# A change to a kernel

A Trainium2 kernel in raw Bass. Each change is traced through the code before it is run; then its result is given, and at the end why.

## The inputs

The reference program's inputs, by name, type and shape:

~~~text
x: float32 [4, 1024, 256]
cond_1024: float32 [4, 256]
ctx_1024: float32 [4, 77, 256]
L0_xcond_w_ada: float32 [256, 2304]
L0_xcond_b_ada: float32 [2304]
L0_xcond_w_qkv: float32 [256, 768]
L0_xcond_b_qkv: float32 [768]
L0_xcond_w_so: float32 [256, 256]
L0_xcond_b_so: float32 [256]
L0_xcond_w_q: float32 [256, 256]
L0_xcond_b_q: float32 [256]
L0_xcond_w_kv: float32 [256, 512]
L0_xcond_b_kv: float32 [512]
L0_xcond_w_co: float32 [256, 256]
L0_xcond_b_co: float32 [256]
L0_xcond_w_m1: float32 [256, 2048]
L0_xcond_b_m1: float32 [2048]
L0_xcond_w_m2: float32 [1024, 256]
L0_xcond_b_m2: float32 [256]
L1_xcond_Wq: float32 [256, 256]
L1_xcond_bq: float32 [256]
L1_xcond_Wkv: float32 [256, 512]
L1_xcond_bkv: float32 [512]
L1_xcond_Wp: float32 [256, 256]
L1_xcond_bp: float32 [256]
L1_xcond_Wss_q: float32 [256, 512]
L1_xcond_bss_q: float32 [512]
L1_xcond_Wss_kv: float32 [256, 512]
L1_xcond_bss_kv: float32 [512]
~~~

## The kernel

This version passes the check below. Parts that the changes do not touch are left out, as marked.

~~~python
from contextlib import ExitStack
import numpy as np
import concourse.bass as bass
from concourse import mybir
F32 = mybir.dt.float32
ALU = mybir.AluOpType
ACT = mybir.ActivationFunctionType
AX = mybir.AxisListType
BATCH, LEN, CH, HEADS, LC = 4, 1024, 256, 16, 77
P = 128
HD = CH // HEADS
KC = CH // P
HH = HEADS // KC
TPB = LEN // P
TILES = BATCH * TPB
SHIFT, TOPK, HID = 64, 16, 1024
HJ = HID // P
# ... lines 18 to 27 stand in the diff
COLS = [("mod_scale", 10), ("mod_shift", 10), ("bq_a", 2), ("bk_a", 2), ("bv_a", 2), ("bq_b", 2), ("bk_b", 2),
        ("bv_b", 2), ("bq_d", 2), ("bk_d", 2), ("bv_d", 2), ("bm1_a", HJ), ("bm1_b", HJ)]
COL = {}
for _name, _n in COLS:
    COL[_name] = sum(n for k, n in COLS[:len(COL)])
NCOLS = sum(n for _, n in COLS)
def block_kernel(nc, a, out):
    ctx = ExitStack()
    with ctx:
        def sb(name, shape, dt=F32, stack=ctx):
            return stack.enter_context(nc.sbuf_tensor(name, shape, dt))
        def sem(name):
            return ctx.enter_context(nc.semaphore(name))
        ps = ctx.enter_context(nc.psum_tensor("ps", [P, 8, 512], F32))
        PS = {s: ps[:, 2 * n:2 * n + 2, :] for n, s in enumerate("ABCD")}
        scratch = {s: nc.dram_tensor(f"v_flat_{s}", [BATCH, HEADS, LC, HD], F32, kind="Internal").ap() for s in "BD"}
        w_qkv = sb("w_qkv_sb", [P, KC, 3 * CH])
        w_so = sb("w_so_sb", [P, KC, CH])
        w_q = sb("w_q_sb", [P, KC, CH])
        w_co = sb("w_co_sb", [P, KC, CH])
        w_m1 = sb("w_m1_sb", [P, KC, 2 * HID])
        w_m2 = sb("w_m2_sb", [P, HJ, CH])
        w_qd = sb("w_qd_sb", [P, KC, CH])
        w_pd = sb("w_pd_sb", [P, KC, CH])
        cols = sb("cols_sb", [P, NCOLS])
        ident = sb("ident_sb", [P, P])
        mask4 = sb("mask4_sb", [P, 4])
        scaleT = sb("scaleT", [P, 10, BATCH])
        shiftT = sb("shiftT", [P, 10, BATCH])
        gate = sb("gate", [P, 3, BATCH, CH])
# ... lines 58 to 64 stand in the diff
        def work(s):
            X[s] = sb(f"x_{s}", [P, CH])
            XN[s] = sb(f"xn_{s}", [P, CH])
            XG[s] = sb(f"xg_{s}", [P, CH])
            HT[s] = sb(f"hT_{s}", [P, KC, P])
            TMP[s] = sb(f"tmp_{s}", [P, CH])
            ST[s] = sb(f"st_{s}", [P, 6])
# ... lines 72 to 85 stand in the diff
            else:
                PR[s] = sb(f"p_{s}", [P, NCH * P])
                PT[s] = sb(f"pT_{s}", [P, NCH, P])
# ... lines 89 to 95 stand in the diff
            rows = sb("rows_sb", [P, 6, CH], F32, early)
            condT = sb("condT_sb", [P, KC, BATCH], F32, early)
            scT = sb("scT", [P, KC, BATCH], F32, early)
            screp = sb("screp", [P, KC, BATCH, P], F32, early)
            w_kv, vn, vf = {}, {}, {}
# ... lines 101 to 107 stand in the diff
            ctxn = sb("ctx_sb", [LC, BATCH, CH], F32, early)
            cn = sb("ctx_norm", [LC, BATCH, CH], F32, early)
            kvT = sb("kvT", [P, KC, BATCH, LC], F32, early)
            cst = sb("ctx_st", [LC, BATCH, 6], F32, early)
# ... lines 112 to 118 stand in the diff
        R = sb("scores_left_B", [P, HEADS, LC])
        MX2 = sb("mx2_B", [P, HEADS, 8])
        work("C")
        SA = sb("silu_C", [P, HJ, P])
        G = sb("hidden_C", [P, HJ, P])
        work("D")
        attention_work("D", LC)
        Y = sb("y_D", [P, CH])
        ld = {n: sem(f"ld_{n}") for n in ("cond", "small", "mod_a", "mod", "gate", "rows", "qkv", "so",
                                             "b", "kv_b", "kv_d", "c", "d", "ctx", "bp")}
        silu_done, rep_done = sem("silu_done"), sem("rep_done")
        mod_ps, mod_done, gate_ps, gate_done, gb_done = (sem(n) for n in (
            "mod_ps", "mod_done", "gate_ps", "gate_done", "gb_done"))
        zeroed, pad_ok = sem("zeroed"), {s: sem(f"pad_ok_{s}") for s in "BD"}
# ... lines 133 to 139 stand in the diff
        stats = per_stage("stats")
        rstd = per_stage("rstd")
        xn_ok = per_stage("xn_ok")
        xg_ok = per_stage("xg_ok")
        h_ps = per_stage("h_ps")
        h_ok = per_stage("h_ok")
        q_ps = per_stage("q_ps", "ABD")
        q_ok = per_stage("q_ok", "ABD")
        kb_ok = per_stage("kb_ok", "ABD")
        s_ps = per_stage("s_ps", "ABD")
        s_rd = per_stage("s_rd", "ABD")
        mx_ok = per_stage("mx_ok", "AD")
        p_ok = per_stage("p_ok", "ABD")
        pt_ps = per_stage("pt_ps", "ABD")
# ... lines 154 to 161 stand in the diff
        top_ok = [sem(f"top_ok_{c}") for c in range(KC)]
        sm_ok = sem("sm_ok")
        e_ok = sem("e_ok")
        u_ps, sa_ok, g_ok = sem("u_ps"), sem("sa_ok"), sem("g_ok")
        y_out = sem("y_out")
        NEXT = {"A": "B", "B": "C", "C": "D"}
        LN = {"A": 0, "B": 1, "C": 2, "D": 3}
        EPS = {"A": EPS0, "B": EPS0, "C": EPS0, "D": EPS1}
        BQ = {"A": "bq_a", "B": "bq_b", "D": "bq_d"}
        BV = {"A": "bv_a", "B": "bv_b", "D": "bv_d"}
        GATE = {0: "C", 1: "B", 2: "C"}
        CV = {"B": "B", "D": "C"}
        WO = {"A": w_so, "B": w_co, "D": w_pd}
        def col(name, n=0):
            return cols[:, COL[name] + n:COL[name] + n + 1]
        def pick(view, t):
            return view[:, t // TPB, :]
        def mod_col(table, idx, t):
            return pick(table[:, idx, :].rearrange("p (b n) -> p b n", n=1), t)
# ... lines 181 to 184 left out
        def run(step, s, i, lag, *more):
            if 0 <= i - lag < TILES:
                step(s, i - lag, *more)
        def starts(i, lag):
            return i == lag
        def first(t):
            return t == 0
        def pairs_view(ap, c):
            return ap[:, c * HH * LC:(c + 1) * HH * LC].rearrange("p (h k) -> p h k", h=HH)
        def score_banks(s, c=None):
            return PS[s][:, :, 0:4 * LC]
        block = ctx.enter_context(nc.Block())
        @block.sync
        def _(sp):
            def load_weights(dst, src, s):
                sp.dma_start(dst, src).then_inc(ld[s], 16)
# ... lines 201 to 203 left out
            def halves(t):
                second = (t // TPB) * PER + (2 * t + 2) % PER
# ... lines 206 to 208 left out
            def load_x(t):
                if not first(t):
                    sp.wait_ge(xn_ok["A"], t)
                    sp.wait_ge(xg_ok["A"], t)
                for n, u in enumerate(halves(t)):
                    sp.dma_start(X["A"][n * SHIFT:(n + 1) * SHIFT, :], block_of(x_blocks, u)).then_inc(x_in["A"], 16)
            def store_y(t):
                sp.wait_ge(tmp_ok["D"], t + 1)
                for n, u in enumerate(halves(t)):
                    sp.dma_start(block_of(out_blocks, u), Y[n * SHIFT:(n + 1) * SHIFT, :]).then_inc(y_out, 16)
            load_weights(condT[:], a["condT"], "cond")
            load_weights(ident[:], a["ident"], "small")
            load_x(0)
            load_weights(w_mod[:, :, 0:4 * P], a["w_mod"][:, :, 0:4 * P], "mod_a")
            load_weights(cols[:], a["cols"], "small")
            load_weights(mask4[:], a["mask4"], "small")
            load_weights(w_qkv[:], a["w_qkv"], "qkv")
            for k in range(KC):
                load_weights(w_mod[:, k, 4 * P:20 * P], a["w_mod"][:, k, 4 * P:20 * P], "mod")
            load_weights(w_gate[:], a["w_gate"], "gate")
            load_weights(vmask[:], a["vmask"], "ctx")
            load_weights(ctxn[:], a["ctxn"], "ctx")
            load_weights(ctxT[:], a["ctxT"], "ctx")
# ... lines 232 to 252 stand in the diff
                    sp.dma_start(vf[s][:, b, 0:NCH - 1, 0:HD],
                                 flat[0:full].rearrange("(c p) d -> p c d", p=P)).then_inc(v_in[s], 16)
                    sp.dma_start(vf[s][0:TAIL, b, NCH - 1, 0:HD], flat[full:PAIRS]).then_inc(v_in[s], 16)
            def load(s, t):
                if not first(t):
# ... lines 258 to 267 left out
            sp.wait_ge(y_out, 32 * TILES)
        @block.gpsimd
        def _(pool):
            g = nc.gpsimd
            selfs = [0]
            def link(ins):
                selfs[0] += 1
# ... lines 275 to 289 stand in the diff
                                    ALU.mult).then_inc(gb_done, 1)
                pool.wait_ge(gb_done, 3)
                g.memset(PR["B"][:, PAIRS:NCH * P], 0.0).then_inc(pad_ok["B"], 1)
            def set_up_context_rstd():
                pool.wait_ge(cstat, 2 * BATCH)
                link(g.tensor_scalar(cve[:], cmv[:, :, 1], EPS1, None, ALU.add))
                g.tensor_tensor(crs[:], cve[:], half_neg[0:LC, :], ALU.pow).then_inc(crstd, 1)
# ... lines 297 to 306 stand in the diff
            def reciprocal_root(s, t):
                pool.wait_ge(stats[s], 2 * t + 2)
                g.tensor_tensor(VE[s][:], MV[s][:, 1:2], eps[:, LN[s] // 3:LN[s] // 3 + 1], ALU.add).then_inc(rstd[s], 1)
                pool.wait_ge(rstd[s], 2 * t + 1)
                g.tensor_tensor(RS[s][:], VE[s][:], half_neg[:, 0:1], ALU.pow).then_inc(rstd[s], 1)
            def gated_bias(s, t):
                if s == "A":
                    pool.wait_ge(x_in[s], 32 * t + 32)
                if s != "D" and not first(t):
                    pool.wait_ge(x_in[NEXT[s]], t)
                if s == "D":
# ... lines 318 to 324 stand in the diff
                    bias = pick(gate_b[:, LN[s]], t)
                    if s != "A":
                        pool.wait_ge(x_in[s], t + 1)
                g.tensor_tensor(XG[s][:], X[s][:], bias, ALU.add).then_inc(xg_ok[s], 1)
            def key_blocks(s, t):
                if first(t):
                    pool.wait_ge(ld["small"], 16 * 3)
                if s == "A":
                    pool.wait_ge(q_ok[s], t + 1)
                else:
                    pool.wait_ge(ck_done[s], 1)
                    if not first(t):
                        pool.wait_ge(s_ps[s], 2 * t)
                for c in range(KC):
# ... lines 339 to 341 left out
                    else:
                        keys = pick(kT[s][:, c], t)
                        n = LC
                    ins = g.tensor_tensor(KB[s][:, c], keys.unsqueeze(1).to_broadcast([P, 4, n]),
                                          mask4[:].unsqueeze(2).to_broadcast([P, 4, n]), ALU.mult)
                ins.then_inc(kb_ok[s], 1)
            def less_max(s, t, c):
                pool.wait_ge(top_ok[c], 4 * t + 1)
                g.tensor_tensor(pairs_view(PR["B"], c), S[:, c * HH:(c + 1) * HH, :],
                                MX["B"][:, c * HH:(c + 1) * HH, 0:1].to_broadcast([P, HH, LC]),
                                ALU.subtract).then_inc(sm_ok, 1)
            def residual(s, t):
# ... lines 354 to 356 left out
                if not first(t):
                    pool.wait_ge(xn_ok[nxt], t)
                    pool.wait_ge(xg_ok[nxt], t)
                g.tensor_tensor(X[nxt][:], XG[s][:], TMP[s][:], ALU.add).then_inc(x_in[nxt], 1)
# ... lines 361 to 386 left out
        def _(act):
            sc = nc.scalar
            def set_up_keys(s):
                act.wait_ge(ck_ps[s], 1)
                for c in range(KC):
                    ins = sc.activation(kT[s][:, c].rearrange("p b k -> p (b k)"), PS["D"][:, c, 0:BATCH * LC],
                                        ACT.Identity, bias=col(f"bk_{s.lower()}", c))
                ins.then_inc(ck_done[s], 1)
            def set_up_values(s):
                act.wait_ge(cv_ps[s], 1)
                sc.copy(vn[s][:].rearrange("k (m n) c -> k m (n c)", m=2), PS[CV[s]][0:LC]).then_inc(cv_done[s], 1)
            def set_up_context():
                act.wait_ge(ct_ps, 1)
                act.wait_ge(mod_done, 5)
                for c in range(KC):
                    for b in range(BATCH):
                        ins = sc.activation(kvT[:, c, b, :], PS["C"][:, c, b * LC:(b + 1) * LC], ACT.Identity,
                                            scale=scaleT[:, 8 + c, b:b + 1], bias=shiftT[:, 8 + c, b:b + 1])
                ins.then_inc(kv_hT, 1)
            def modulate(s, t):
                act.wait_ge(h_ps[s], t + 1)
                if first(t):
                    act.wait_ge(mod_done, LN[s] + 1)
                for c in range(KC):
                    ins = sc.activation(HT[s][:, c, :], PS[s][:, 1, c * P:(c + 1) * P], ACT.Identity,
                                        scale=mod_col(scaleT, 2 * LN[s] + c, t), bias=mod_col(shiftT, 2 * LN[s] + c, t))
                ins.then_inc(h_ok[s], 1)
            def queries(s, t):
                act.wait_ge(q_ps[s], t + 1)
                for c in range(KC):
                    ins = sc.activation(QT[s][:, c, :], PS[s][:, 0, c * P:(c + 1) * P], ACT.Identity, bias=col(BQ[s], c))
                if s == "A":
# ... lines 419 to 425 stand in the diff
                    act.wait_ge(s_rd[s], 2 * t + c + 1)
                    w = PR[s][:, c * HH:(c + 1) * HH, :]
                    sc.activation(w, w, ACT.Exp, scale=SCALE).then_inc(p_ok[s], 1)
                elif s == "B":
                    act.wait_ge(sm_ok, 2 * t + c + 1)
                    w = pairs_view(PR[s], c)
                    sc.activation(w, w, ACT.Exp, scale=SCALE).then_inc(e_ok, 1)
                else:
                    act.wait_ge(s_rd[s], 2 * t + c + 1)
                    w = pairs_view(PR[s], c)
                    sc.activation(w, w, ACT.Exp, scale=SCALE).then_inc(p_ok[s], 1)
            def copy_scores(s, t, c):
                act.wait_ge(s_ps["B"], 2 * t + c + 1)
                sc.copy(S[:, c * HH:(c + 1) * HH, :].rearrange("p (j h) k -> p j (h k)", j=2),
                        score_banks("B")).then_inc(s_rd["B"], 1)
            def weights_out(s, t, c):
                act.wait_ge(pt_ps[s], 2 * t + c + 1)
                if s == "A":
                    ins = sc.copy(PT[s][:, c * HH:(c + 1) * HH, :].rearrange("p (j h) q -> p j (h q)", j=2), PS[s])
                elif c == 0:
                    ins = sc.copy(PT[s][:, 0:4, :].rearrange("p c q -> p (c q)"), PS[s][:, 0, :])
                else:
# ... lines 448 to 458 stand in the diff
            def body(i):
                run(weights_out, "A", i, 1, 1)
# ... lines 461 to 468 stand in the diff
                run(modulate, "C", i, 2)
                run(exponentials, "D", i, 3, 1)
                run(weights_out, "D", i, 3, 0)
# ... lines 472 to 490 left out
                run(silu, "C", i, 2, 6)
                run(silu, "C", i, 2, 7)
                run(exponentials, "B", i, 1, 0)
# ... lines 494 to 500 stand in the diff
                run(modulate, "D", i, 2)
            act.wait_ge(ld["cond"], 16)
            sc.activation(scT[:], condT[:], ACT.Silu).then_inc(silu_done, 1)
            act.wait_ge(ld["small"], 16 * 3)
            iterate(body)
        @block.vector
        def _(dve):
            v = nc.vector
            def set_up_condition():
                dve.wait_ge(silu_done, 1)
                for c in range(KC):
                    ins = v.tensor_copy(screp[:, c], scT[:, c, :].unsqueeze(2).to_broadcast([P, BATCH, P]))
                ins.then_inc(rep_done, 1)
            def set_up_context_statistics():
                dve.wait_ge(ld["ctx"], 16 * 3)
# ... lines 516 to 520 left out
            def set_up_context():
                dve.wait_ge(crstd, 1)
                for b in range(BATCH):
                    ins = v.tensor_scalar(cn[:, b, :], ctxn[:, b, :], cmv[:, b, 0:1], crs[:, b:b + 1],
                                          ALU.subtract, ALU.mult)
                ins.then_inc(cnorm, 1)
            def set_up_modulation(ln):
                dve.wait_ge(mod_ps, ln + 1)
                if ln == 0:
                    dve.wait_ge(ld["small"], 16 * 3)
                mod = PS["D"][:, ln % 2, 0:16].rearrange("p (m i b) -> p m i b", m=2, b=BATCH)
                for m, (table, name) in enumerate(((scaleT, "mod_scale"), (shiftT, "mod_shift"))):
                    ins = v.scalar_tensor_tensor(
                        out=table[:, 2 * ln:2 * ln + 2, :], in0=mod[:, m], scalar=1.0 - m,
                        in1=cols[:, COL[name] + 2 * ln:COL[name] + 2 * ln + 2].unsqueeze(2).to_broadcast([P, KC, BATCH]),
                        op0=ALU.add, op1=ALU.add)
                ins.then_inc(mod_done, 1)
            def set_up_gate(n):
                dve.wait_ge(gate_ps, n + 1)
                if n == 0:
                    dve.wait_ge(ld["rows"], 16)
# ... lines 542 to 547 stand in the diff
                if not first(t):
                    dve.wait_ge(xn_ok[s], t)
                dve.wait_ge(stats[s], 2 * t + 1)
                v.bn_aggr(MV[s][:], ST[s][:]).then_inc(stats[s], 1)
            def normalise(s, t):
                dve.wait_ge(rstd[s], 2 * t + 2)
                if not first(t):
                    dve.wait_ge(h_ps[s], t)
                v.tensor_scalar(XN[s][:], X[s][:], MV[s][:, 0:1], RS[s][:], ALU.subtract, ALU.mult).then_inc(xn_ok[s], 1)
            def maxima(s, t, c):
                dve.wait_ge(s_ps[s], 2 * t + c + 1)
                view = (PS[s].rearrange("p j (h k) -> p j h k", h=4) if s == "A"
                        else score_banks(s).rearrange("p j (h k) -> p j h k", h=4))
                v.tensor_reduce(MX[s][:, c * HH:(c + 1) * HH, 0].rearrange("p (j h) -> p j h", j=2), view,
                                AX.X, ALU.max).then_inc(mx_ok[s], 1)
                dve.wait_ge(mx_ok[s], 2 * t + c + 1)
                w = PR[s][:, c * HH:(c + 1) * HH, :] if s == "A" else pairs_view(PR[s], c)
                n = P if s == "A" else LC
                v.tensor_tensor(w.rearrange("p (j h) k -> p j h k", j=2), view,
                                MX[s][:, c * HH:(c + 1) * HH, 0:1].rearrange("p (j h) o -> p j h o", j=2)
                                .to_broadcast([P, 2, 4, n]), ALU.subtract).then_inc(s_rd[s], 1)
            def select(s, t, c, step):
                if step == 0:
                    dve.wait_ge(s_rd["B"], 2 * t + c + 1)
                else:
                    dve.wait_ge(top_ok[c], 4 * t + step)
                for h in range(c * HH, (c + 1) * HH):
                    if step == 0:
                        ins = v.max(MX["B"][:, h, :], S[:, h, :])
                    elif step == 1:
                        ins = v.match_replace(R[:, h, :], MX["B"][:, h, :], S[:, h, :], LOW)
                    elif step == 2:
# ... lines 580 to 583 left out
            def keep_chosen(s, t, c):
                dve.wait_ge(top_ok[c], 4 * t + 4)
                dve.wait_ge(e_ok, 2 * t + c + 1)
                w = PR["B"][:, c * HH * LC:(c + 1) * HH * LC]
                v.scalar_tensor_tensor(out=w, in0=R[:, c * HH:(c + 1) * HH, :].rearrange("p h k -> p (h k)"), scalar=LOW,
# ... lines 589 to 602 stand in the diff
                        dve.wait_ge(y_out, 32 * t)
                    v.tensor_tensor(Y[:], y, XG[s][:], ALU.add).then_inc(tmp_ok[s], 1)
                    return
                if first(t):
# ... lines 607 to 609 left out
                v.tensor_tensor(TMP[s][:], y, pick(gate[:, LN[s]], t), ALU.mult).then_inc(tmp_ok[s], 1)
            def hidden(s, t, j):
                dve.wait_ge(sa_ok, HJ * t + j + 1)
                v.scalar_tensor_tensor(out=G[:, j, :], in0=PS["C"][:, j % 2, P:2 * P], scalar=col("bm1_b", j),
                                       in1=SA[:, j, :], op0=ALU.add, op1=ALU.mult).then_inc(g_ok, 1)
            def body(i):
                run(maxima, "A", i, 1, 1)
                if starts(i, 1):
# ... lines 618 to 623 stand in the diff
                run(normalise_output, "B", i, 2)
                run(gated, "D", i, 4)
                run(maxima, "D", i, 3, 0)
# ... lines 627 to 633 left out
                run(normalise, "B", i, 1)
                run(hidden, "C", i, 2, 0)
                run(hidden, "C", i, 2, 1)
# ... lines 637 to 642 stand in the diff
                    set_up_modulation(0)
                    set_up_modulation(1)
                    set_up_modulation(2)
# ... lines 646 to 661 left out
                    set_up_modulation(3)
                    set_up_gate(0)
                run(select, "B", i, 1, 1, 3)
# ... lines 665 to 671 stand in the diff
            mm = nc.tensor.matmul
            def set_up_modulation(ln):
                if ln == 0:
                    pe.wait_ge(silu_done, 1)
                    pe.wait_ge(ld["mod_a"], 16)
                elif ln == 1:
                    pe.wait_ge(ld["mod"], 32)
                if ln >= 2:
                    pe.wait_ge(mod_done, ln - 1)
                for i in range(4 * ln, 4 * ln + 4):
                    for c in range(KC):
                        ins = mm(PS["D"][:, ln % 2, i % 4 * BATCH:(i % 4 + 1) * BATCH], w_mod[:, c, i * P:(i + 1) * P], scT[:, c, :],
                                 start=(c == 0), stop=(c == KC - 1))
                ins.then_inc(mod_ps, 1)
            def set_up_gate(n):
                if n == 0:
                    pe.wait_ge(rep_done, 1)
                    pe.wait_ge(ld["gate"], 16)
                if n == 2:
                    pe.wait_ge(gate_done, 1)
                for b in range(BATCH):
                    for c in range(KC):
                        ins = mm(PS[GATE[n]][:, b // 2, (b % 2) * CH:(b % 2 + 1) * CH], screp[:, c, b, :],
                                 w_gate[:, c, n * CH:(n + 1) * CH], start=(c == 0), stop=(c == KC - 1))
                ins.then_inc(gate_ps, 1)
            def set_up_keys(s):
                if s == "B":
                    pe.wait_ge(mod_done, 5)
# ... lines 700 to 706 stand in the diff
                for c in range(KC):
                    for k in range(KC):
# ... lines 709 to 714 stand in the diff
                else:
                    pe.wait_ge(kv_hT, 1)
                src = ctxT if s == "B" else kvT
                for b in range(BATCH):
                    for k in range(KC):
                        ins = mm(PS[CV[s]][0:LC, b // 2, (b % 2) * CH:(b % 2 + 1) * CH], src[:, k, b, :],
                                 w_kv[s][:, k, CH:2 * CH], start=(k == 0), stop=(k == KC - 1))
                ins.then_inc(cv_ps[s], 1)
            def set_up_context():
                pe.wait_ge(gate_done, 3)
                pe.wait_ge(cnorm, 1)
                for c in range(KC):
                    for b in range(BATCH):
                        ins = nc.tensor.transpose(PS["C"][:, c, b * LC:(b + 1) * LC], cn[:, b, c * P:(c + 1) * P],
                                                  ident[0:LC, 0:LC])
                ins.then_inc(ct_ps, 1)
            def transpose_h(s, t):
                pe.wait_ge(xn_ok[s], t + 1)
                if first(t):
                    if s == "A":
                        pe.wait_ge(ld["small"], 16 * 3)
# ... lines 736 to 739 left out
                    else:
                        pe.wait_ge(ck_done["D"], 1)
                for c in range(KC):
                    ins = nc.tensor.transpose(PS[s][:, 1, c * P:(c + 1) * P], XN[s][:, c * P:(c + 1) * P], ident[:])
                ins.then_inc(h_ps[s], 1)
# ... lines 745 to 751 stand in the diff
                for c in range(4 if s == "A" else 2):
                    for k in range(KC):
                        ins = mm(PS[s][:, 0, c * P:(c + 1) * P], w[:, k, c * P:(c + 1) * P], HT[s][:, k, :],
                                 start=(k == 0), stop=(k == KC - 1))
                if s == "A":
                    for k in range(KC):
                        ins = mm(PS[s][:, 1, CH:2 * CH], HT[s][:, k, :], w[:, k, 2 * CH:3 * CH],
                                 start=(k == 0), stop=(k == KC - 1))
                ins.then_inc(q_ps[s], 1)
            def scores(s, t, c):
# ... lines 762 to 766 left out
                n = 4 * (P if s == "A" else LC)
                for j in range(2):
                    rows_ = slice(64 * j, 64 * j + 64)
                    ins = mm(PS[s][:, j, 0:n], QT[s][rows_, c, :], KB[s][rows_, c].rearrange("p h k -> p (h k)"),
                             start=True, stop=True)
                ins.then_inc(s_ps[s], 1)
            def transpose_p(s, t, c):
                if c == 0:
                    pe.wait_ge(s_rd[s], 2 * t + 2)
                    if s != "A" and first(t):
                        pe.wait_ge(pad_ok[s], 1)
                else:
                    pe.wait_ge(pt_ok[s], 2 * t + 1)
                pe.wait_ge(p_ok[s], 2 * t + c + 1)
                if s == "A":
                    for h in range(HH):
                        ins = nc.tensor.transpose(PS[s][:, h // 4, (h % 4) * P:(h % 4 + 1) * P],
                                                  PR[s][:, c * HH + h, :], ident[:])
                else:
                    for n in (range(4) if c == 0 else range(4, NCH)):
                        bank = 1 if 4 <= n < 8 else 0
# ... lines 788 to 820 stand in the diff
                    pe.wait_ge(h_ok["C"], t + 1)
                    if first(t):
                        pe.wait_ge(ld["c"], 32)
# ... lines 824 to 827 left out
                for half in range(2):
                    for k in range(KC):
                        m = half * HID + j * P
                        ins = mm(PS["C"][:, j % 2, half * P:(half + 1) * P], w_m1[:, k, m:m + P], HT["C"][:, k, :],
                                 start=(k == 0), stop=(k == KC - 1))
                ins.then_inc(u_ps, 1)
            def down(s, t, half):
                if half == 0:
                    pe.wait_ge(g_ok, HJ * t + HJ)
                for j in range(half * HJ // 2, (half + 1) * HJ // 2):
                    ins = mm(PS["C"][:, 0, 0:CH], G[:, j, :], w_m2[:, j, :], start=(j == 0), stop=(j == HJ - 1))
                if half == 1:
                    ins.then_inc(y_ps["C"], 1)
            def body(i):
# ... lines 842 to 847 left out
                    set_up_values("D")
                run(project_q, "A", i, 0)
                if starts(i, 0):
# ... lines 851 to 859 stand in the diff
                    set_up_gate(0)
                run(down, "C", i, 2, 0)
                run(transpose_p, "B", i, 1, 0)
                run(down, "C", i, 2, 1)
                run(scores, "A", i, 0, 1)
# ... lines 865 to 894 stand in the diff
                    set_up_values("B")
                run(transpose_p, "D", i, 2, 0)
                run(up, "C", i, 1, 0)
# ... lines 898 to 908 left out
def _chunks(w):
    return np.ascontiguousarray(w.reshape(-1, P, w.shape[-1]).transpose(1, 0, 2))
def _laid_out(i):
    n = {k: np.asarray(v) for k, v in i.items()}
    L0 = {k[9:]: v for k, v in n.items() if k.startswith("L0_xcond_")}
    L1 = {k[9:]: v for k, v in n.items() if k.startswith("L1_xcond_")}
    parts = lambda v, k: np.split(v, k, axis=-1)
    ada, bada = parts(L0["w_ada"], 9), parts(L0["b_ada"], 9)
    wq, bq = parts(L1["Wss_q"], 2), parts(L1["bss_q"], 2)
    wk, bk = parts(L1["Wss_kv"], 2), parts(L1["bss_kv"], 2)
    bqkv, bkv0, bkv1, bm1 = parts(L0["b_qkv"], 3), parts(L0["b_kv"], 2), parts(L1["bkv"], 2), parts(L0["b_m1"], 2)
    flat = np.concatenate([bada[1], bada[4], bada[7], bq[0], bk[0], bada[0], bada[3], bada[6], bq[1], bk[1],
# ... lines 921 to 927 stand in the diff
        "ctxT": np.ascontiguousarray(n["ctx_1024"].transpose(2, 0, 1).reshape(KC, P, BATCH, LC).transpose(1, 0, 2, 3)),
        "ctxn": np.ascontiguousarray(n["ctx_1024"].transpose(1, 0, 2)),
        "cols": np.ascontiguousarray(flat.reshape(-1, P).T),
        "rows": np.stack([bada[2], bada[5], bada[8], L0["b_so"], L0["b_co"], L0["b_m2"], L1["bp"]])[None],
        "w_mod": _chunks(np.concatenate([ada[1], ada[0], ada[4], ada[3], ada[7], ada[6], wq[0], wq[1], wk[0], wk[1]], 1)),
        "w_gate": _chunks(np.concatenate([ada[2], ada[5], ada[8]], 1)),
        "w_qkv": _chunks(L0["w_qkv"]), "w_so": _chunks(L0["w_so"]), "w_q": _chunks(L0["w_q"]),
        "w_kv": _chunks(L0["w_kv"]), "w_co": _chunks(L0["w_co"]), "w_m1": _chunks(L0["w_m1"]),
        "w_m2": _chunks(L0["w_m2"]), "Wq": _chunks(L1["Wq"]), "Wkv": _chunks(L1["Wkv"]), "Wp": _chunks(L1["Wp"]),
        "ident": np.eye(P, dtype=np.float32),
        "mask4": (np.arange(P)[:, None] % 64 // HD == np.arange(4)[None, :]).astype(np.float32),
        "vmask": ((pair < PAIRS) & (pair // LC == head)).astype(np.float32),
    }
def kernel(**inputs):
# ... lines 942 to 948 left out
    out = nc.dram_tensor("out_0", (BATCH, LEN, CH), F32, kind="ExternalOutput").ap()
# ... lines 950 to 952 left out
~~~

## The check

Each version is built for the chip and then run in the instruction-level simulator with its race detector on. The run must end, and the outputs must be finite and agree with the reference within bounds. A version can fail by a data race, a semaphore race, a deadlock, NaN or inf, wrong values, a read of memory that it has not written, or a refusal by the build. The simulator fills memory that was never written with NaN and refuses most reads of bytes that still belong to an earlier tile.

## Change 1, to the kernel above

~~~diff
--- before.py
+++ after.py
@@ -18,10 +18,10 @@
 PAIRS = HEADS * LC
 NCH = -(-PAIRS // P)
 TAIL = PAIRS - (NCH - 1) * P
-V1 = HD + 1
-H0 = [P * c // LC for c in range(NCH)]
-NH = [min(P * c + P - 1, PAIRS - 1) // LC - H0[c] + 1 for c in range(NCH)]
-NHM = max(NH)
+HP = HEADS // 2
+QUAD = 32
+CHUNK_PAIRS = [sorted({i // LC // 2 for i in range(P * n, min(P * n + P, PAIRS))}) for n in range(NCH)]
+PAIR_CHUNKS = [[(n, CHUNK_PAIRS[n].index(p)) for n in range(NCH) if p in CHUNK_PAIRS[n]] for p in range(HP)]
 SCALE = 1.0 / float(HD) ** 0.5
 LOW = -3.0e38
 EPS0, EPS1 = 1e-6, 1e-5
@@ -58,7 +58,8 @@
         gate_b = sb("gate_b", [P, 3, BATCH, CH])
         bp_row = sb("bp_row", [P, CH])
         kT = {s: sb(f"kT_{s}", [P, KC, BATCH, LC]) for s in "BD"}
-        vblk = {s: sb(f"vblk_{s}", [P, BATCH, NCH, NHM * V1]) for s in "BD"}
+        vblk = {s: sb(f"vblk_{s}", [P, BATCH, NCH, 2, QUAD]) for s in "BD"}
+        pair_ones = sb("pair_ones", [P, NCH, 2, QUAD])
         half_neg = sb("half_neg", [P, BATCH])
         eps = sb("eps", [P, 2])
         X, XN, XG, HT, TMP, ST, MV, VE, RS = ({} for _ in range(9))
@@ -72,14 +73,13 @@
             MV[s] = sb(f"mv_{s}", [P, 2])
             VE[s] = sb(f"ve_{s}", [P, 1])
             RS[s] = sb(f"rstd_{s}", [P, 1])
-        QT, KB, PR, PT, O, OT, MX, RC = ({} for _ in range(8))
+        QT, KB, PR, PT, OT, MX, RC = ({} for _ in range(7))
         def attention_work(s, pairs):
             QT[s] = sb(f"qT_{s}", [P, KC, P])
             KB[s] = sb(f"kblk_{s}", [P, KC, 4, pairs])
-            O[s] = sb(f"o_{s}", [P, HEADS, HD])
             OT[s] = sb(f"oT_{s}", [P, KC, P])
             MX[s] = sb(f"mx_{s}", [P, HEADS, 8])
-            RC[s] = sb(f"rc_{s}", [P, HEADS, 1])
+            RC[s] = sb(f"rc_{s}", [P, KC * P])
             if pairs == P:
                 PR[s] = sb(f"p_{s}", [P, HEADS, P])
                 PT[s] = sb(f"pT_{s}", [P, HEADS, P])
@@ -89,7 +89,10 @@
         work("A")
         attention_work("A", P)
         kTa = sb("kT_A", [P, KC, P])
-        va = sb("v_A", [P, HEADS, V1])
+        va = sb("v_A", [P, HP, 2, QUAD])
+        va_heads = bass.AP(tensor=va[:].tensor, offset=va[:].offset,
+                           ap=[list(va[:].ap[0]), [2 * QUAD, HP], [QUAD + HD, 2], [1, HD]])
+        head_ones = sb("head_ones", [P, 2, QUAD])
         with ExitStack() as early:
             w_mod = sb("w_mod_sb", [P, KC, 20 * P], F32, early)
             w_gate = sb("w_gate_sb", [P, KC, 3 * CH], F32, early)
@@ -101,7 +104,7 @@
             def context_buffers(s):
                 w_kv[s] = sb(f"w_kv_{s}_sb", [P, KC, 2 * CH], F32, early)
                 vn[s] = sb(f"v_nat_{s}", [LC, BATCH, CH], F32, early)
-                vf[s] = sb(f"v_flat_sb_{s}", [P, BATCH, NCH, V1], F32, early)
+                vf[s] = sb(f"v_flat_sb_{s}", [P, BATCH, NCH, HD], F32, early)
             ctxT = sb("ctxT_sb", [P, KC, BATCH, LC], F32, early)
             context_buffers("B")
             context_buffers("D")
@@ -112,7 +115,8 @@
             cmv = sb("ctx_mv", [LC, BATCH, 2], F32, early)
             cve = sb("ctx_ve", [LC, BATCH], F32, early)
             crs = sb("ctx_rstd", [LC, BATCH], F32, early)
-            vmask = sb("vmask_sb", [P, NCH, NHM], F32, early)
+            vmask = sb("vmask_sb", [P, NCH, 4], F32, early)
+            bv_rep = sb("bv_rep", [P, 3, KC, P], F32, early)
         work("B")
         attention_work("B", LC)
         S = sb("scores_B", [P, HEADS, LC])
@@ -133,7 +137,8 @@
         cstat, crstd, cnorm, ct_ps, kv_hT = (sem(n) for n in ("cstat", "crstd", "cnorm", "ct_ps", "kv_hT"))
         ck_ps, ck_done, cv_ps, cv_done, v_out, v_in, vb_done = (
             {s: sem(f"{n}_{s}") for s in "BD"} for n in ("ck_ps", "ck_done", "cv_ps", "cv_done", "v_out", "v_in", "vb_done"))
-        pool_self, dve_self = sem("pool_self"), sem("dve_self")
+        pool_self = sem("pool_self")
+        bv_ok, bias_ps, bias_done = sem("bv_ok"), sem("bias_ps"), sem("bias_done")
         def per_stage(name, stages="ABCD"):
             return {s: sem(f"{name}_{s}") for s in stages}
         x_in = per_stage("x_in")
@@ -154,8 +159,6 @@
         pt_ok = per_stage("pt_ok", "ABD")
         pv_ps = per_stage("pv_ps", "ABD")
         rc_ok = per_stage("rc_ok", "ABD")
-        o_ok = per_stage("o_ok", "ABD")
-        ot_ps = per_stage("ot_ps", "ABD")
         ot_ok = per_stage("ot_ok", "ABD")
         y_ps = per_stage("y_ps")
         tmp_ok = per_stage("tmp_ok")
@@ -232,21 +235,21 @@
             load_weights(rows[:], a["rows"][:, 0:6, :].partition_broadcast(P).rearrange("p a n c -> p (a n) c"), "rows")
             load_weights(w_kv["B"][:], a["w_kv"], "kv_b")
             load_weights(w_so[:], a["w_so"], "so")
+            load_weights(w_co[:], a["w_co"], "so")
+            load_weights(w_pd[:], a["Wp"], "so")
+            load_weights(bp_row[:], a["rows"][:, 6, :].partition_broadcast(P).rearrange("p a c -> p (a c)"), "bp")
             load_weights(w_kv["D"][:], a["Wkv"], "kv_d")
             load_weights(w_q[:], a["w_q"], "b")
-            load_weights(w_co[:], a["w_co"], "b")
             load_weights(w_m1[:], a["w_m1"], "c")
             load_weights(w_m2[:], a["w_m2"], "c")
             load_weights(w_qd[:], a["Wq"], "d")
-            load_weights(w_pd[:], a["Wp"], "d")
-            load_weights(bp_row[:], a["rows"][:, 6, :].partition_broadcast(P).rearrange("p a c -> p (a c)"), "bp")
             def set_up_flat(s):
                 sp.wait_ge(cv_done[s], 1)
                 for b in range(BATCH):
                     sp.dma_start(scratch[s][b].rearrange("h k d -> k h d"),
                                  vn[s][:, b, :].rearrange("k (h d) -> k h d", h=HEADS)).then_inc(v_out[s], 16)
                 sp.wait_ge(v_out[s], 16 * BATCH)
-                sp.wait_ge(zeroed, 6)
+                sp.wait_ge(zeroed, 8)
                 full = (NCH - 1) * P
                 for b in range(BATCH):
                     flat = scratch[s][b].rearrange("h k d -> (h k) d")
@@ -275,15 +278,18 @@
                 ins.then_inc(pool_self, 1)
                 pool.wait_ge(pool_self, selfs[0])
             g.memset(half_neg[:], -0.5).then_inc(zeroed, 1)
-            g.memset(va[:, :, HD:V1], 1.0).then_inc(zeroed, 1)
+            g.memset(va[:], 0.0).then_inc(zeroed, 1)
             for s in "BD":
-                link(g.memset(vf[s][:], 0.0))
-                g.memset(vf[s][:, :, :, HD:V1], 1.0).then_inc(zeroed, 1)
+                g.memset(vf[s][:], 0.0).then_inc(zeroed, 1)
+            link(g.memset(head_ones[:], 0.0))
+            g.memset(head_ones[:, 0, 0:HD], 1.0).then_inc(zeroed, 1)
+            g.memset(head_ones[:, 1, HD:QUAD], 1.0).then_inc(zeroed, 1)
             g.memset(eps[:, 0:1], EPS0).then_inc(zeroed, 1)
             g.memset(eps[:, 1:2], EPS1).then_inc(zeroed, 1)
-            pool.wait_ge(zeroed, 6)
+            pool.wait_ge(zeroed, 8)
             def set_up_gates():
                 pool.wait_ge(ld["rows"], 16)
+                pool.wait_ge(bias_done, 2)
                 for n in range(3):
                     pool.wait_ge(gate_done, n + 1)
                     g.tensor_tensor(gate_b[:, n], gate[:, n], rows[:, 3 + n:4 + n, :].to_broadcast([P, BATCH, CH]),
@@ -297,10 +303,13 @@
             def set_up_values(s):
                 pool.wait_ge(v_in[s], 32 * BATCH)
                 pool.wait_ge(ld["ctx"], 16 * 3)
+                if s == "B":
+                    g.tensor_copy(pair_ones[:].rearrange("p c m (n d) -> p c (m n) d", n=2),
+                                  vmask[:].unsqueeze(3).to_broadcast([P, NCH, 4, HD]))
                 for b in range(BATCH):
-                    ins = g.tensor_tensor(vblk[s][:, b].rearrange("p c (n v) -> p c n v", n=NHM),
-                                          vf[s][:, b].unsqueeze(2).to_broadcast([P, NCH, NHM, V1]),
-                                          vmask[:].unsqueeze(3).to_broadcast([P, NCH, NHM, V1]), ALU.mult)
+                    ins = g.tensor_tensor(vblk[s][:, b].rearrange("p c m (n d) -> p c (m n) d", n=2),
+                                          vf[s][:, b].unsqueeze(2).to_broadcast([P, NCH, 4, HD]),
+                                          vmask[:].unsqueeze(3).to_broadcast([P, NCH, 4, HD]), ALU.mult)
                 ins.then_inc(vb_done[s], 1)
                 if s == "D":
                     g.memset(PR[s][:, PAIRS:NCH * P], 0.0).then_inc(pad_ok[s], 1)
@@ -318,7 +327,7 @@
                     if not first(t):
                         pool.wait_ge(tmp_ok["D"], t)
                     else:
-                        pool.wait_ge(ld["bp"], 16)
+                        pool.wait_ge(bias_done, 3)
                     bias = bp_row[:]
                     pool.wait_ge(x_in[s], t + 1)
                 else:
@@ -419,7 +428,9 @@
                     for c in range(KC):
                         sc.activation(kTa[:, c, :], PS[s][:, 0, (KC + c) * P:(KC + c + 1) * P], ACT.Identity,
                                       bias=col("bk_a", c))
-                    ins = sc.copy(va[:, :, 0:HD], PS[s][:, 1, CH:2 * CH].rearrange("p (h d) -> p h d", h=HEADS))
+                    if first(t):
+                        act.wait_ge(zeroed, 8)
+                    ins = sc.copy(va_heads, PS[s][:, 1, CH:2 * CH].rearrange("p (m n d) -> p m n d", m=HP, n=2))
                 ins.then_inc(q_ok[s], 1)
             def exponentials(s, t, c):
                 if s == "A":
@@ -448,11 +459,6 @@
                     sc.copy(PT[s][:, 4:8, :].rearrange("p c q -> p (c q)"), PS[s][:, 1, :])
                     ins = sc.copy(PT[s][:, 8:NCH, :].rearrange("p c q -> p (c q)"), PS[s][:, 0, 0:(NCH - 8) * P])
                 ins.then_inc(pt_ok[s], 1)
-            def output_t(s, t):
-                act.wait_ge(ot_ps[s], t + 1)
-                for c in range(KC):
-                    ins = sc.activation(OT[s][:, c, :], PS[s][:, 1, c * P:(c + 1) * P], ACT.Identity, bias=col(BV[s], c))
-                ins.then_inc(ot_ok[s], 1)
             def silu(s, t, j):
                 act.wait_ge(u_ps, HJ * t + j + 1)
                 sc.activation(SA[:, j, :], PS["C"][:, j % 2, 0:P], ACT.Silu, bias=col("bm1_a", j)).then_inc(sa_ok, 1)
@@ -461,8 +467,6 @@
                 if starts(i, 1):
                     set_up_keys("B")
                 run(queries, "D", i, 3)
-                run(output_t, "B", i, 2)
-                run(output_t, "A", i, 1)
                 if starts(i, 1):
                     set_up_values("B")
                 run(exponentials, "D", i, 3, 0)
@@ -494,7 +498,6 @@
                 run(exponentials, "B", i, 1, 1)
                 run(exponentials, "A", i, 0, 0)
                 run(weights_out, "B", i, 1, 0)
-                run(output_t, "D", i, 3)
                 run(weights_out, "B", i, 1, 1)
                 run(exponentials, "A", i, 0, 1)
                 run(weights_out, "A", i, 0, 0)
@@ -542,6 +545,16 @@
                 v.tensor_tensor(gate[:, n].rearrange("p (m b) c -> p m b c", m=2),
                                 PS[GATE[n]].rearrange("p m (b c) -> p m b c", b=2),
                                 rows[:, n:n + 1, :].unsqueeze(1).to_broadcast([P, 2, 2, CH]), ALU.add).then_inc(gate_done, 1)
+            def spread_value_bias():
+                dve.wait_ge(ld["small"], 16 * 3)
+                for n, name in enumerate(("bv_a", "bv_b", "bv_d")):
+                    ins = v.tensor_copy(bv_rep[:, n], cols[:, COL[name]:COL[name] + KC].unsqueeze(2).to_broadcast([P, KC, P]))
+                ins.then_inc(bv_ok, 1)
+            def set_up_bias():
+                dve.wait_ge(bias_ps, 1)
+                dve.wait_ge(ld["bp"], 16)
+                for n, row in enumerate((rows[:, 3, :], rows[:, 4, :], bp_row[:])):
+                    v.tensor_tensor(row, PS["D"][:, n // 2, n % 2 * CH:(n % 2 + 1) * CH], row, ALU.add).then_inc(bias_done, 1)
             def statistics(s, t):
                 dve.wait_ge(x_in[s], 32 * t + 32 if s == "A" else t + 1)
                 v.bn_stats(ST[s][:], X[s][:]).then_inc(stats[s], 1)
@@ -589,14 +602,13 @@
                                        in1=w, op0=ALU.is_equal, op1=ALU.mult).then_inc(p_ok["B"], 1)
             def normalise_output(s, t):
                 dve.wait_ge(pv_ps[s], t + 1)
-                acc = PS[s][:, 0, 0:HEADS * V1].rearrange("p (h v) -> p h v", h=HEADS)
-                v.reciprocal(RC[s][:], acc[:, :, HD:V1]).then_inc(rc_ok[s], 1)
+                v.reciprocal(RC[s][:], PS[s][:, 0, KC * P:2 * KC * P]).then_inc(rc_ok[s], 1)
                 dve.wait_ge(rc_ok[s], t + 1)
-                v.tensor_tensor(O[s][:], acc[:, :, 0:HD], RC[s][:].to_broadcast([P, HEADS, HD]),
-                                ALU.mult).then_inc(o_ok[s], 1)
+                v.tensor_tensor(OT[s][:].rearrange("p c q -> p (c q)"), PS[s][:, 0, 0:KC * P], RC[s][:],
+                                ALU.mult).then_inc(ot_ok[s], 1)
             def gated(s, t):
                 dve.wait_ge(y_ps[s], t + 1)
-                y = PS[s][:, 0, 0:CH]
+                y = PS[s][:, 0 if s == "C" else 1, 0:CH]
                 if s == "D":
                     dve.wait_ge(xg_ok[s], t + 1)
                     if not first(t):
@@ -618,6 +630,7 @@
                     set_up_gate(1)
                     set_up_modulation(4)
                     set_up_gate(2)
+                    set_up_bias()
                     set_up_context()
                 run(statistics, "D", i, 3)
                 run(normalise, "D", i, 3)
@@ -637,6 +650,7 @@
                 run(statistics, "A", i, 0)
                 if starts(i, 0):
                     set_up_condition()
+                    spread_value_bias()
                 run(hidden, "C", i, 2, 2)
                 run(normalise, "A", i, 0)
                 if starts(i, 0):
@@ -665,7 +679,7 @@
                 run(normalise_output, "D", i, 3)
                 run(keep_chosen, "B", i, 1, 1)
                 run(gated, "C", i, 2)
-            dve.wait_ge(zeroed, 6)
+            dve.wait_ge(zeroed, 8)
             iterate(body)
         @block.tensor
         def _(pe):
@@ -700,7 +714,7 @@
                     pe.wait_ge(ld["ctx"], 16 * 3)
                     pe.wait_ge(ld["kv_b"], 16)
                 else:
-                    pe.wait_ge(ck_done["B"], 1)
+                    pe.wait_ge(bias_done, 3)
                     pe.wait_ge(kv_hT, 1)
                     pe.wait_ge(ld["kv_d"], 16)
                 src = ctxT if s == "B" else kvT
@@ -709,6 +723,15 @@
                         ins = mm(PS["D"][:, c, 0:BATCH * LC], w_kv[s][:, k, c * P:(c + 1) * P],
                                  src[:, k].rearrange("p b k -> p (b k)"), start=(k == 0), stop=(k == KC - 1))
                 ins.then_inc(ck_ps[s], 1)
+            def set_up_bias():
+                pe.wait_ge(ck_done["B"], 1)
+                pe.wait_ge(bv_ok, 1)
+                pe.wait_ge(ld["so"], 16 * 3)
+                for n, w in enumerate((w_so, w_co, w_pd)):
+                    for k in range(KC):
+                        ins = mm(PS["D"][:, n // 2, n % 2 * CH:(n % 2 + 1) * CH], bv_rep[:, n, k, :], w[:, k, :],
+                                 start=(k == 0), stop=(k == KC - 1))
+                ins.then_inc(bias_ps, 1)
             def set_up_values(s):
                 if s == "B":
                     pe.wait_ge(gate_done, 2)
@@ -745,7 +768,7 @@
             def project_q(s, t):
                 pe.wait_ge(h_ok[s], t + 1)
                 if first(t):
-                    pe.wait_ge(ld[{"A": "qkv", "B": "b", "D": "d"}[s]], 32 if s != "A" else 16)
+                    pe.wait_ge(ld[{"A": "qkv", "B": "b", "D": "d"}[s]], 16)
                 else:
                     pe.wait_ge(tmp_ok[s], t)
                 w = {"A": w_qkv, "B": w_q, "D": w_qd}[s]
@@ -788,33 +811,36 @@
                         ins = nc.tensor.transpose(PS[s][:, bank, (n % 4) * P:(n % 4 + 1) * P],
                                                   PR[s][:, n * P:(n + 1) * P], ident[:])
                 ins.then_inc(pt_ps[s], 1)
-            def weigh_values(s, t, part, parts):
-                if part == 0:
-                    pe.wait_ge(pt_ok[s], 2 * t + 2)
+            def weigh_values(s, t):
+                pe.wait_ge(pt_ok[s], 2 * t + 2)
                 if s == "A":
-                    for h in range(part * HEADS // parts, (part + 1) * HEADS // parts):
-                        ins = mm(PS[s][:, 0, h * V1:(h + 1) * V1], PT[s][:, h, :], va[:, h, :], start=True, stop=True)
-                else:
-                    if first(t) and part == 0:
+                    for base in (0, KC * P):
+                        for c in range(KC):
+                            for n in range(2):
+                                for j in range(4):
+                                    m = 4 * c + j
+                                    w = va[:, m, n, :] if base == 0 else head_ones[:, n, :]
+                                    ins = mm(PS[s][QUAD * j:QUAD * (j + 1), 0, base + c * P:base + (c + 1) * P], w,
+                                             PT[s][:, 2 * m + n, :], start=(n == 0), stop=(n == 1))
+                else:
+                    if first(t):
                         pe.wait_ge(vb_done[s], 1)
-                    for n in range(part * NCH // parts, (part + 1) * NCH // parts):
-                        ins = mm(PS[s][:, 0, H0[n] * V1:(H0[n] + NH[n]) * V1], PT[s][:, n, :],
-                                 pick(vblk[s][:, :, n, 0:NH[n] * V1], t), start=(n == 0), stop=(n == NCH - 1),
-                                 skip_group_check=True)
-                if part == parts - 1:
-                    ins.then_inc(pv_ps[s], 1)
-            def transpose_o(s, t):
-                pe.wait_ge(o_ok[s], t + 1)
-                for c in range(KC):
-                    ins = nc.tensor.transpose(PS[s][:, 1, c * P:(c + 1) * P],
-                                              O[s][:].rearrange("p h d -> p (h d)")[:, c * P:(c + 1) * P], ident[:])
-                ins.then_inc(ot_ps[s], 1)
+                    for base in (0, KC * P):
+                        for c in range(KC):
+                            for step in range(3):
+                                for j in range(4):
+                                    parts = PAIR_CHUNKS[4 * c + j]
+                                    if step >= len(parts):
+                                        continue
+                                    n, slot = parts[step]
+                                    w = vblk[s][:, t // TPB, n, slot, :] if base == 0 else pair_ones[:, n, slot, :]
+                                    ins = mm(PS[s][QUAD * j:QUAD * (j + 1), 0, base + c * P:base + (c + 1) * P], w,
+                                             PT[s][:, n, :], start=(step == 0), stop=(step == len(parts) - 1))
+                ins.then_inc(pv_ps[s], 1)
             def project_o(s, t):
                 pe.wait_ge(ot_ok[s], t + 1)
-                if first(t) and s == "A":
-                    pe.wait_ge(ld["so"], 16)
                 for k in range(KC):
-                    ins = mm(PS[s][:, 0, 0:CH], OT[s][:, k, :], WO[s][:, k, :], start=(k == 0), stop=(k == KC - 1))
+                    ins = mm(PS[s][:, 1, 0:CH], OT[s][:, k, :], WO[s][:, k, :], start=(k == 0), stop=(k == KC - 1))
                 ins.then_inc(y_ps[s], 1)
             def up(s, t, j):
                 if j == 0:
@@ -851,9 +877,8 @@
                     set_up_modulation(1)
                     set_up_modulation(2)
                 run(up, "C", i, 2, 6)
-                run(weigh_values, "D", i, 3, 0, 2)
                 run(up, "C", i, 2, 7)
-                run(weigh_values, "D", i, 3, 1, 2)
+                run(weigh_values, "D", i, 3)
                 run(scores, "A", i, 0, 0)
                 if starts(i, 0):
                     set_up_modulation(3)
@@ -865,30 +890,24 @@
                 if starts(i, 0):
                     set_up_gate(1)
                     set_up_modulation(4)
-                run(transpose_o, "D", i, 3)
                 run(transpose_p, "B", i, 1, 1)
                 run(project_o, "D", i, 3)
-                run(weigh_values, "B", i, 1, 0, 2)
                 run(transpose_p, "A", i, 0, 0)
                 if starts(i, 0):
                     set_up_gate(2)
-                run(weigh_values, "B", i, 1, 1, 2)
+                run(weigh_values, "B", i, 1)
                 run(transpose_h, "D", i, 2)
                 run(transpose_p, "A", i, 0, 1)
                 if starts(i, 0):
                     set_up_keys("B")
-                run(transpose_o, "B", i, 1)
+                    set_up_bias()
                 run(project_q, "D", i, 2)
-                run(weigh_values, "A", i, 0, 0, 4)
                 run(scores, "D", i, 2, 0)
                 run(project_o, "B", i, 1)
-                run(weigh_values, "A", i, 0, 1, 4)
-                run(weigh_values, "A", i, 0, 2, 4)
-                run(weigh_values, "A", i, 0, 3, 4)
+                run(weigh_values, "A", i, 0)
                 if starts(i, 0):
                     set_up_context()
                 run(scores, "D", i, 2, 1)
-                run(transpose_o, "A", i, 0)
                 run(transpose_h, "C", i, 1)
                 run(project_o, "A", i, 0)
                 if starts(i, 0):
@@ -921,7 +940,7 @@
                            bqkv[0], bqkv[1], bqkv[2], L0["b_q"], bkv0[0], bkv0[1], L1["bq"], bkv1[0], bkv1[1],
                            bm1[0], bm1[1]])
     pair = np.arange(NCH)[None, :, None] * P + np.arange(P)[:, None, None]
-    head = np.array(H0)[None, :, None] + np.arange(NHM)[None, None, :]
+    head = np.array([[2 * m + n for m in (CHUNK_PAIRS[c] + [HEADS])[:2] for n in range(2)] for c in range(NCH)])[None]
     return {
         "x": n["x"],
         "condT": np.ascontiguousarray(n["cond_1024"].T.reshape(KC, P, BATCH).transpose(1, 0, 2)),
~~~

### Trace

**1. Hunks in order.**
- Constants: V1, H0, NH, NHM go; HP=8, QUAD=32, CHUNK_PAIRS and PAIR_CHUNKS come.
- Buffers: vblk becomes [P,4,10,2,32]; pair_ones, va [P,8,2,32], va_heads, head_ones and bv_rep are new; O is dropped; RC is [P,256]; vf is [P,4,10,16]; vmask is [P,10,4].
- Semaphores: bv_ok, bias_ps, bias_done added; dve_self, o_ok, ot_ps removed.
- SP: w_co and w_pd move to `so`, `bp` loads earlier, zeroed target is 8.
- Pool: new memsets, waits on bias_done, vblk and pair_ones fill.
- ACT: va_heads copy; output_t removed.
- DVE: spread_value_bias and set_up_bias; normalise_output writes OT; `gated` reads bank 1 for A, B, D.
- PE: set_up_bias, 32-column weigh_values, no transpose_o, project_o into bank 1.
- Host: head table for vmask.

**2. Counts.** zeroed: half_neg 1, va 1, vf 2, head_ones 2, eps 2 = 8, matching every printed `zeroed, 8`. `so` carries three loads and PE waits 48. `b` and `d` carry one each and project_q waits 16. These agree.

**3. Chunk tables.** Pair p covers rows 154p to 154p+153. Pair 0 uses chunks 0,1; pair 3 (462–615) uses 3,4; pair 4 (616–769) uses 4,5,6; pair 7 uses 8,9. No chunk holds more than two pairs, and the longest list is 3, which `range(3)` covers. Chunk 0 has heads 0,1,32,33 in vmask; the last two never match, so slot 1 is zero. The vmask shape is [P,10,4].

**4. Output layout.** For m=4c+j, half n, element d, the output partition is 32j+16n+d in column block c. Channel (2m+n)*16+d equals 128c+32j+16n+d, as the weight chunks require. va_heads steps 64, 48, 1, so an odd head lands at columns 16:32 of its own slot. head_ones and pair_ones give the denominator in the same partitions. The values agree.

**5. Accumulation.** In bank 0 of PS[s], do the starts of four j groups clear one another? Each writes its own quadrant, and the Trainium skill's PSUM page states that the clear acts per bank and 32-partition quadrant. In one quadrant, c=0 finishes before c=1 starts, and base 0 before base 256. Pair 4 stops at step 2. No open group is cleared. Start partitions 0, 32, 64, 96 are legal.

**6. First reads.** ACT waits `zeroed, 8` before writing va, and that copy raises q_ok, which leads through KB and scores to weigh_values; va zeros and head_ones are therefore ready. pair_ones is written by Pool ahead of the instructions ending in vb_done. bv_rep is signalled by bv_ok. The vf memset precedes the DMAs by the zeroed wait.

**7. Bias set-up.** PE waits ck_done B, bv_ok and `so`, then writes PS["D"] bank 0 columns 0:512 and bank 1 columns 0:256. DVE adds these onto rows 3, 4 and bp_row, raising bias_done three times. Keys D wait for 3. Could this lock up? PE at i=0 waits for ACT's set_up_keys("B") at i=1; ACT needs only transpose_p A(0,1) first, which PE issued earlier. DVE's set_up_bias follows gates 1 and 2, whose PE work was also issued. Pool needs bias_done 2, and DVE reaches it before set_up_context. No cycle shows. Since normalised weights sum to one, adding bv·W+b is exact algebra.

**8. Aliased early memory and space.** rows lies at about 26.6–32.8 KB of the early region, under R, MX2 and X_C. Those are written on the B and C chain, which needs gate_b and hence Pool's read of rows. bv_rep ends near 75 KB while the late buffers end near 68 KB, so it is not overlaid. The persistent part is about 128.3 KB and the early part about 75.0 KB, 203 KB in all against about 212,800 bytes; it fits with over 9 KB left.

**9. normalise_output.** One PSUM input in each instruction. Reciprocal to multiply is fenced by rc_ok. OT(t-1) is last read by project_o(t-1), ahead of weigh_values(t) on PE. PT copies out of bank 1 are complete by `pt_ok, 2t+2` before project_o writes there.

**10. Who next writes bank 1?** project_o now puts y in `PS[s][:, 1, 0:CH]`, and `gated` reads it there. `transpose_h` writes `PS[s][:, 1, c * P:(c + 1) * P]`, exactly the same 256 columns. Its printed wait for later tiles is `pe.wait_ge(xn_ok[s], t + 1)`. Lines 736–739 are left out, but they sit between the inner `if s == "A"` and the inner `else`, so they belong to that first(t) chain. The wait `tmp_ok[s], t` stands only in project_q, after transpose_h, where it guarded the old y in bank 0.

**11. Does xn_ok imply that gated is done, for D?** PE at i=3 runs project_o D(0), then transpose_h D(1). The latter needs xn_ok D ≥ 2, from normalise D(1). DVE at i=4 runs `run(statistics, "D", i, 3)` and `run(normalise, "D", i, 3)`, that is tile 1, and afterwards normalise_output B and `run(gated, "D", i, 4)`, tile 0. So xn_ok D reaches 2 before gated D(0) is issued. PE may transpose into bank 1 while DVE has not read, or is reading, y(0).

**12. Could another path order them?** Of D's semaphores, Pool's residual into X_D(1) waits xn_ok and xg_ok of tile 0 only. gated_bias D(0) waits bias_done and x_in, not tmp_ok. normalise D(1) waits `h_ps["D"], 1` and rstd. gated_bias D(1) does wait tmp_ok D 1, but it feeds xg_ok, not xn_ok. None requires gated D(0). The pattern repeats for a middle tile: at DVE i=12, normalise D(9) precedes gated D(8). The last such pair is tiles 31 and 30.

**13. Other stages.** C keeps y in bank 0. For A and B the placement of `gated` is not printed, so nothing is claimed there.

**14. Weighing.** The arithmetic, set-up chain and counts hold. The D stage has an unordered PE write over a DVE read of the same PSUM bytes from tile 1 onward, on the printed program order. Overwritten y could also give wrong values, but the missing order is the earlier fault and exists on every schedule. The forecast is a data race in PS["D"] bank 1.

Verdict before the run: it fails with a data race (chance of passing: 6 in 100).

### Result

The version failed with a data race.

~~~text
PsumBankConflict: PSUM bank conflict (core 0): DVE READ(ps) and the earlier PE WRITE(ps) both use PSUM bank 7, partitions 0-31, and nothing orders them: the earlier instruction is PE instruction #632 and engine DVE is only synchronized with PE instructions through #630.
Prior Instruction I-10650 :  PE Matmult out=[dt.float32@ps_set+3712:[[4096, 128], [1, 128]]] in=[dt.float32@ident_sb_set:[[128, 128], [1, 128]], dt.float32@xn_D_set+128:[[256, 128], [1, 128]]] start_tensor_calc=True stop_tensor_calc=True is_transpose=True tile_size=(128, 128) tile_position=(0, 0)  update:S[h_ps_D]++1
Current Instruction I-4977 : DVE TensorTensor wait:S[xg_ok_D]>=1 out=[dt.float32@y_D_set:[[256, 128], [1, 256]]] in=[dt.float32@ps_set+3584:[[4096, 128], [1, 256]], dt.float32@xg_D_set:[[256, 128], [1, 256]]] op=AluOpType.add  update:S[tmp_ok_D]++1
~~~

## Trying a fix

Steps 10 and 11 found it: PE #632 is the second half of `transpose_h` for D, offset 3712 in bank 7, and I-4977 is `gated`'s read from 3584 behind `xg_ok_D`. A repair must put `tmp_ok[s]` ahead of that transpose for stages with y in bank 1.

~~~diff
--- before.py
+++ after.py
@@ -754,4 +754,6 @@
             def transpose_h(s, t):
                 pe.wait_ge(xn_ok[s], t + 1)
+                if s != "C" and not first(t):
+                    pe.wait_ge(tmp_ok[s], t)
                 if first(t):
                     if s == "A":
~~~

`tmp_ok[s]` reaches t when `gated` has read y(t-1), so bank 1 is free before the transpose. The new risk is deadlock: for D(1), DVE needs only `normalise_output` B(2) and `gated` D(0) after `normalise` D(1); PE issued their matmuls earlier. For A and B the order likely exists already, through the residual. Wrong values that the race stopped short of showing remain possible, but the layout was recounted and holds. A pass is likely. Chance of passing: 88 in 100.

The patched version passed the check.

The run confirms that the wait closes the race and brings no deadlock; it was not run on a chip. The patch cures the fault and keeps the whole change. It gives up overlap: `transpose_h` D(1) and all later PE work wait for `gated` D(0). "A repair must put `tmp_ok[s]`" is too strong: issuing `gated` D before `normalise` D on DVE would order them too (not run). The A and B waits were not tested alone; that they add nothing rests on left-out lines.

## Why change 1 failed

The deciding rule is the one that the message applies: a write and another engine's read of the same PSUM bank and partitions need an order between them. So a bank's next writer has to come, by its own wait or through other waits and program order, after the last reader of what it overwrites. Before the change y lay in bank 0, which `project_q` overwrites after `tmp_ok[s], t`. Bank 1 then held `transpose_o`'s result, whose reader raised ot_ok, and `project_o` awaits that before the next `transpose_h`.

A chip would be harmed too: the Trainium skill's PSUM page says colliding accesses raise an error with wrong data, and a transpose landing earlier simply destroys y (not run).

The trace in hindsight. The forecast was right. Steps 10 and 11 decided it, and they hold. Recounted: bytes (about 128.2 KB persistent, 74.9 early), zeroed total 8, chunk tables, va_heads steps 64, 48, 1, and tiles 31 and 30 as the last pair.

Steps 7, 8 and 12 lean partly on left-out lines: Pool's set-up order, the protection of `rows`, and the opening of `residual`. The patched version keeps the arithmetic, bias set-up and buffers, so its pass settles the doubts of steps 7 and 8 for the check; the failed run had already borne out step 12.

To carry over. When a result moves to another PSUM bank, find the next writer of that bank and check that something orders it after the result's reader, be it its own wait, an earlier wait on its engine or a chain of both; a wait that its engine reaches only after that writer does not protect the result from it.
